# Start-up steps of both attention layers reordered: first block's keys and values projected ahead of its queries on TensorE, ScalarE and GpSimd, with semaphore housekeeping in setup

A Trainium2 kernel in raw Bass, reviewed for correctness before it was run.

## The reference

~~~python
import numpy as np
import jax
import jax.numpy as jnp
def _softmax(x, axis=-1):
    return jax.nn.softmax(x, axis=axis)
def _gelu(x):
    return jax.nn.gelu(x, approximate=True)
def _silu(x):
    return jax.nn.silu(x)
def _sigmoid(x):
    return jax.nn.sigmoid(x)
def _layernorm(x, axis=-1, eps=1e-05):
    m = jnp.mean(x, axis=axis, keepdims=True)
    v = jnp.var(x, axis=axis, keepdims=True)
    return (x - m) / jnp.sqrt(v + eps)
def _scatter_add(tgt, idx, src, axis=0):
    return tgt.at[idx].add(src)
def _segment_sum(src, seg, n):
    return jax.ops.segment_sum(src, seg, n)
kernel_name = 'mk_flamingo_gated_d2_seqx_r8_6703db'
def setup_inputs(seed: int=0):
    np.random.seed(seed)
    _w = jnp.asarray
    def _rec_inputs():
        import jax
        import jax.numpy as jnp
        _rk = jax.random.key(seed)
        x = -0.0002928 + 1 * jax.random.normal(jax.random.fold_in(_rk, 1), (32, 128, 128), jnp.float32)
        _lenS = 128 - jax.random.randint(jax.random.fold_in(_rk, 7), (32,), 0, max(1, 128 // 4) + 1, jnp.int32)
        _lenS2 = 120 - jax.random.randint(jax.random.fold_in(_rk, 8), (32,), 0, max(1, 120 // 4) + 1, jnp.int32)
        _ctx_1024P = jax.random.normal(jax.random.fold_in(_rk, 11), (32, 16, 128), jnp.float32)
        _ctx_1024c = jax.random.dirichlet(jax.random.fold_in(_rk, 511), 0.3 * jnp.ones((16,), jnp.float32), (32, 120))
        _ctx_1024t = jnp.einsum('bsk,bkd->bsd', _ctx_1024c, _ctx_1024P)
        _ctx_1024t = _ctx_1024t * jax.lax.rsqrt(jnp.mean(jnp.square(_ctx_1024t)) + 1e-12) * 0.953939
        ctx_1024 = -1.39393e-06 + 0.999914 * (_ctx_1024t + 0.3 * jax.random.normal(jax.random.fold_in(_rk, 611), (32, 120, 128), jnp.float32))
        fside_BxSxS2_0 = -1.47943e-05 + 1.00017 * jax.random.normal(jax.random.fold_in(_rk, 13), (32, 128, 120), jnp.float32)
        _validS = jnp.arange(128)[None, :] < _lenS[:, None]
        _validS2 = jnp.arange(120)[None, :] < _lenS2[:, None]
        _causal = jnp.tril(jnp.ones((128, 128), dtype=bool))
        mask_1x1xSxS2_bk0 = jnp.logical_not(jnp.broadcast_to(_validS2[0:1, None, None, :], (1, 1, 128, 120)))
        mask_BxS2_bf0 = jnp.logical_not(jnp.ones((32, 120), dtype=bool))
        _g = jax.random.normal(jax.random.fold_in(_rk, 9001), (2, 2), jnp.float32)
        _g = jnp.sign(_g) * jnp.maximum(jnp.abs(_g), 1.0) + (_g == 0) * 1.0
        g_xattn = _g[0]
        g_ffn = _g[1]
        return (x, ctx_1024, fside_BxSxS2_0, mask_1x1xSxS2_bk0, mask_BxS2_bf0, g_xattn, g_ffn)
    x, ctx_1024, fside_BxSxS2_0, mask_1x1xSxS2_bk0, mask_BxS2_bf0, g_xattn, g_ffn = _rec_inputs()
    def _L0_xattn_setup():
        import jax, jax.numpy as jnp
        import numpy as np
        D_MODEL = 128
        H = 16
        DK = D_MODEL // H
        B, S = (2, 256)
        NEG = -1000000000.0
        key = jax.random.key(seed)
        ks = jax.random.split(key, 7)
        scale = 1.0 / np.sqrt(D_MODEL)
        inp = {'q': jax.random.normal(ks[0], (B, S, D_MODEL), jnp.float32), 'k': jax.random.normal(ks[1], (B, S, D_MODEL), jnp.float32), 'v': jax.random.normal(ks[2], (B, S, D_MODEL), jnp.float32), 'mask': jnp.tril(jnp.ones((S, S), dtype=bool))[None, None, :, :], 'w_q': jax.random.normal(ks[3], (D_MODEL, D_MODEL), jnp.float32) * scale, 'w_k': jax.random.normal(ks[4], (D_MODEL, D_MODEL), jnp.float32) * scale, 'w_v': jax.random.normal(ks[5], (D_MODEL, D_MODEL), jnp.float32) * scale, 'w_o': jax.random.normal(ks[6], (D_MODEL, D_MODEL), jnp.float32) * scale}
        return inp
    _L0_xattn_all = _L0_xattn_setup()
    _L0_xattn_in = {k: v for k, v in _L0_xattn_all.items() if k in ('w_q', 'w_k', 'w_v', 'w_o')}
    del _L0_xattn_all
    def _L0_ffn_setup():
        import jax, jax.numpy as jnp
        import numpy as np
        E = 64
        K = 6
        CAP = 64
        ROUTE_SCALE = 1.0
        key = jax.random.key(seed)
        ks = jax.random.split(key, 9)
        B, S, D, I = (2, 128, 128, 88)
        SI = 2 * I
        s = 0.02
        return {'x': jax.random.normal(ks[0], (B, S, D), jnp.float32), 'gate_w': jax.random.normal(ks[1], (E, D), jnp.float32) * s, 'gate_b': jnp.zeros((E,), jnp.float32), 'w1': jax.random.normal(ks[2], (E, I, D), jnp.float32) * s, 'w2': jax.random.normal(ks[3], (E, D, I), jnp.float32) * s, 'w3': jax.random.normal(ks[4], (E, I, D), jnp.float32) * s, 'ws1': jax.random.normal(ks[5], (SI, D), jnp.float32) * s, 'ws2': jax.random.normal(ks[6], (D, SI), jnp.float32) * s, 'ws3': jax.random.normal(ks[7], (SI, D), jnp.float32) * s}
    _L0_ffn_all = _L0_ffn_setup()
    _L0_ffn_in = {k: v for k, v in _L0_ffn_all.items() if k in ('gate_w', 'gate_b', 'w1', 'w2', 'w3', 'ws1', 'ws2', 'ws3')}
    del _L0_ffn_all
    def _L1_xattn_setup():
        import jax, jax.numpy as jnp
        import numpy as np
        key = jax.random.key(seed)
        ks = jax.random.split(key, 8)
        B, T, D, H = (4, 256, 128, 16)
        s_in = float(np.sqrt(2.0 / (D + 3 * D)))
        s_out = float(np.sqrt(2.0 / (D + D)))
        return {'query': jax.random.normal(ks[0], (B, T, D), jnp.float32), 'key': jax.random.normal(ks[1], (B, T, D), jnp.float32), 'value': jax.random.normal(ks[2], (B, T, D), jnp.float32), 'attention_bias': jax.random.normal(ks[3], (B, T, T), jnp.float32), 'in_proj_weight': jax.random.normal(ks[4], (3 * D, D), jnp.float32) * s_in, 'in_proj_bias': jnp.zeros((3 * D,), jnp.float32), 'out_w': jax.random.normal(ks[5], (D, D), jnp.float32) * s_out, 'out_b': jnp.zeros((D,), jnp.float32), 'head_scales': jnp.ones((H,), jnp.float32) + 0.1 * jax.random.normal(ks[6], (H,), jnp.float32), 'key_padding_mask': jnp.zeros((B, T), bool)}
    _L1_xattn_all = _L1_xattn_setup()
    _L1_xattn_in = {k: v for k, v in _L1_xattn_all.items() if k in ('in_proj_weight', 'in_proj_bias', 'out_w', 'out_b', 'head_scales')}
    del _L1_xattn_all
    def _L1_ffn_setup():
        import jax, jax.numpy as jnp
        import numpy as np
        from math import ceil
        CAPACITY_FACTOR = 2.0
        MIN_CAPACITY = 4
        key = jax.random.key(seed)
        ks = jax.random.split(key, 4)
        B, S, D, Di, E = (4, 256, 128, 512, 8)
        x = jax.random.normal(ks[0], (B, S, D), dtype=jnp.float32)
        Wr = jax.random.normal(ks[1], (D, E), dtype=jnp.float32) * D ** (-0.5)
        W1 = jax.random.normal(ks[2], (E, D, Di), dtype=jnp.float32) * D ** (-0.5)
        b1 = jnp.zeros((E, Di), dtype=jnp.float32)
        W2 = jax.random.normal(ks[3], (E, Di, D), dtype=jnp.float32) * Di ** (-0.5)
        b2 = jnp.zeros((E, D), dtype=jnp.float32)
        return {'x': x, 'Wr': Wr, 'W1': W1, 'b1': b1, 'W2': W2, 'b2': b2}
    _L1_ffn_all = _L1_ffn_setup()
    _L1_ffn_in = {k: v for k, v in _L1_ffn_all.items() if k in ('Wr', 'W1', 'b1', 'W2', 'b2')}
    del _L1_ffn_all
    return {'x': x, 'ctx_1024': ctx_1024, 'fside_BxSxS2_0': fside_BxSxS2_0, 'mask_1x1xSxS2_bk0': mask_1x1xSxS2_bk0, 'mask_BxS2_bf0': mask_BxS2_bf0, 'g_xattn': g_xattn, 'g_ffn': g_ffn, 'L0_xattn_w_q': _L0_xattn_in['w_q'], 'L0_xattn_w_k': _L0_xattn_in['w_k'], 'L0_xattn_w_v': _L0_xattn_in['w_v'], 'L0_xattn_w_o': _L0_xattn_in['w_o'], 'L0_ffn_gate_w': _L0_ffn_in['gate_w'], 'L0_ffn_gate_b': _L0_ffn_in['gate_b'], 'L0_ffn_w1': _L0_ffn_in['w1'], 'L0_ffn_w2': _L0_ffn_in['w2'], 'L0_ffn_w3': _L0_ffn_in['w3'], 'L0_ffn_ws1': _L0_ffn_in['ws1'], 'L0_ffn_ws2': _L0_ffn_in['ws2'], 'L0_ffn_ws3': _L0_ffn_in['ws3'], 'L1_xattn_in_proj_weight': _L1_xattn_in['in_proj_weight'], 'L1_xattn_in_proj_bias': _L1_xattn_in['in_proj_bias'], 'L1_xattn_out_w': _L1_xattn_in['out_w'], 'L1_xattn_out_b': _L1_xattn_in['out_b'], 'L1_xattn_head_scales': _L1_xattn_in['head_scales'], 'L1_ffn_Wr': _L1_ffn_in['Wr'], 'L1_ffn_W1': _L1_ffn_in['W1'], 'L1_ffn_b1': _L1_ffn_in['b1'], 'L1_ffn_W2': _L1_ffn_in['W2'], 'L1_ffn_b2': _L1_ffn_in['b2']}
def reference(x, ctx_1024, fside_BxSxS2_0, mask_1x1xSxS2_bk0, mask_BxS2_bf0, g_xattn, g_ffn, L0_xattn_w_q, L0_xattn_w_k, L0_xattn_w_v, L0_xattn_w_o, L0_ffn_gate_w, L0_ffn_gate_b, L0_ffn_w1, L0_ffn_w2, L0_ffn_w3, L0_ffn_ws1, L0_ffn_ws2, L0_ffn_ws3, L1_xattn_in_proj_weight, L1_xattn_in_proj_bias, L1_xattn_out_w, L1_xattn_out_b, L1_xattn_head_scales, L1_ffn_Wr, L1_ffn_W1, L1_ffn_b1, L1_ffn_W2, L1_ffn_b2):
    import jax
    import jax.numpy as jnp
    def _L0_xattn_ref(q, k, v, mask, w_q, w_k, w_v, w_o):
        import jax, jax.numpy as jnp
        import numpy as np
        D_MODEL = 128
        H = 16
        DK = D_MODEL // H
        B, S = (2, 256)
        NEG = -1000000000.0
        query = q @ w_q.T
        key_ = k @ w_k.T
        value = v @ w_v.T
        def split(x):
            return x.reshape(x.shape[0], x.shape[1], H, DK).transpose(0, 2, 1, 3)
        qh, kh, vh = (split(query), split(key_), split(value))
        scores = jnp.einsum('bhqd,bhkd->bhqk', qh, kh) / jnp.sqrt(jnp.float32(DK))
        scores = jnp.where(mask, scores, NEG)
        attn = jax.nn.softmax(scores, axis=-1)
        out = jnp.einsum('bhqk,bhkd->bhqd', attn, vh)
        out = out.transpose(0, 2, 1, 3).reshape(out.shape[0], -1, H * DK)
        return out @ w_o.T
    def _L0_ffn_ref(x, gate_w, gate_b, w1, w2, w3, ws1, ws2, ws3):
        import jax, jax.numpy as jnp
        import numpy as np
        E = 64
        K = 6
        CAP = 64
        ROUTE_SCALE = 1.0
        shape = x.shape
        D = shape[-1]
        xf = x.reshape(-1, D)
        T = xf.shape[0]
        scores = jax.nn.softmax(xf @ gate_w.T, axis=-1)
        _, idx = jax.lax.top_k(scores + gate_b, K)
        weights = jnp.take_along_axis(scores, idx, axis=1) * ROUTE_SCALE
        flat_e = idx.reshape(-1)
        order = jnp.argsort(flat_e)
        se = flat_e[order]
        counts = jnp.bincount(flat_e, length=E)
        starts = jnp.cumsum(counts) - counts
        pos = jnp.arange(T * K) - starts[se]
        tok = order // K
        xb = jnp.zeros((E, CAP, D), xf.dtype).at[se, pos].set(xf[tok], mode='drop')
        h = jax.nn.silu(jnp.einsum('ecd,eid->eci', xb, w1)) * jnp.einsum('ecd,eid->eci', xb, w3)
        yb = jnp.einsum('eci,edi->ecd', h, w2)
        valid = (pos < CAP).astype(xf.dtype)
        contrib = yb[se, jnp.minimum(pos, CAP - 1)]
        wf = weights.reshape(-1)[order] * valid
        y = jnp.zeros_like(xf).at[tok].add(contrib * wf[:, None])
        z = jax.nn.silu(xf @ ws1.T) * (xf @ ws3.T) @ ws2.T
        return (y + z).reshape(shape)
    def _L1_xattn_ref(query, key, value, attention_bias, in_proj_weight, in_proj_bias, out_w, out_b, head_scales, key_padding_mask):
        import jax, jax.numpy as jnp
        import numpy as np
        B, Tq, D = query.shape
        Tk = key.shape[1]
        H = head_scales.shape[0]
        hd = D // H
        scaling = 1.0 / np.sqrt(hd)
        qw, kw, vw = jnp.split(in_proj_weight, 3, axis=0)
        qb, kb, vb = jnp.split(in_proj_bias, 3)
        q = (query @ qw.T + qb).reshape(B, Tq, H, hd).transpose(0, 2, 1, 3)
        k = (key @ kw.T + kb).reshape(B, Tk, H, hd).transpose(0, 2, 1, 3)
        v = (value @ vw.T + vb).reshape(B, Tk, H, hd).transpose(0, 2, 1, 3)
        scores = jnp.einsum('bhqd,bhkd->bhqk', q, k) * scaling
        scores = scores + attention_bias[:, None, :, :]
        scores = jnp.where(key_padding_mask[:, None, None, :], -jnp.inf, scores)
        attn = jax.nn.softmax(scores, axis=-1)
        out = jnp.einsum('bhqk,bhkd->bhqd', attn, v)
        out = out * head_scales[None, :, None, None]
        out = out.transpose(0, 2, 1, 3).reshape(B, Tq, D)
        return out @ out_w.T + out_b
    def _L1_ffn_ref(x, Wr, W1, b1, W2, b2):
        import jax, jax.numpy as jnp
        import numpy as np
        from math import ceil
        CAPACITY_FACTOR = 2.0
        MIN_CAPACITY = 4
        B, S, D = x.shape
        E = Wr.shape[1]
        N = B * S
        k = max(MIN_CAPACITY, ceil(N * CAPACITY_FACTOR / E))
        xt = x.reshape(N, D)
        scores = jax.nn.softmax(xt @ Wr, axis=-1)
        G, idx = jax.lax.top_k(scores.T, k)
        X_in = xt[idx]
        h = jax.nn.gelu(jnp.einsum('ekd,edh->ekh', X_in, W1) + b1[:, None, :], approximate=False)
        X_e = jnp.einsum('ekh,ehd->ekd', h, W2) + b2[:, None, :]
        contrib = (G[..., None] * X_e).reshape(E * k, D)
        out = jnp.zeros((N, D), dtype=x.dtype).at[idx.reshape(-1)].add(contrib)
        return out.reshape(B, S, D)
    x = x + jnp.tanh(g_xattn[0]) * _L0_xattn_ref(_layernorm(x, axis=-1), ctx_1024, ctx_1024, mask_1x1xSxS2_bk0, L0_xattn_w_q, L0_xattn_w_k, L0_xattn_w_v, L0_xattn_w_o)
    x = x + jnp.tanh(g_ffn[0]) * _L0_ffn_ref(_layernorm(x, axis=-1), L0_ffn_gate_w, L0_ffn_gate_b, L0_ffn_w1, L0_ffn_w2, L0_ffn_w3, L0_ffn_ws1, L0_ffn_ws2, L0_ffn_ws3)
    x = x + jnp.tanh(g_xattn[1]) * _L1_xattn_ref(_layernorm(x, axis=-1), ctx_1024, ctx_1024, fside_BxSxS2_0, L1_xattn_in_proj_weight, L1_xattn_in_proj_bias, L1_xattn_out_w, L1_xattn_out_b, L1_xattn_head_scales, mask_BxS2_bf0)
    x = x + jnp.tanh(g_ffn[1]) * _L1_ffn_ref(_layernorm(x, axis=-1), L1_ffn_Wr, L1_ffn_W1, L1_ffn_b1, L1_ffn_W2, L1_ffn_b2)
    return x
_drawn_inputs = setup_inputs
def setup_inputs(seed=0):
    import zlib
    import numpy as np
    out = dict(_drawn_inputs(seed))
    spreads = {'g_ffn': (-1.0, 0.6),
     'L0_ffn_gate_b': (0.0, 0.8),
     'L1_xattn_in_proj_bias': (0.0, 0.1),
     'L1_xattn_out_b': (0.0, 0.1),
     'L1_ffn_b1': (0.0, 0.417),
     'L1_ffn_b2': (0.0, 0.277)}
    factors = {'L0_ffn_gate_w': 8.0,
     'L0_ffn_w1': 8.0,
     'L0_ffn_w2': 8.0,
     'L0_ffn_w3': 8.0,
     'L0_ffn_ws1': 7.472,
     'L0_ffn_ws2': 6.972,
     'L0_ffn_ws3': 7.069,
     'L1_xattn_head_scales': 3.999}
    for name, (base, spread) in spreads.items():
        noise = np.random.default_rng([zlib.crc32(name.encode()), seed]).standard_normal(out[name].shape)
        drawn = base * np.exp(spread * noise) if base else spread * noise
        out[name] = jnp.asarray(drawn.astype(out[name].dtype))
    for name, factor in factors.items():
        out[name] = (out[name] * factor).astype(out[name].dtype)
    return out
~~~

## The kernel before

This version passed the check below.

Parts that the change does not touch are left out, as marked.

~~~python
from contextlib import ExitStack
import concourse.bass as bass
from concourse import mybir
F32 = mybir.dt.float32
BF16 = mybir.dt.bfloat16
F32R = mybir.dt.float32r
U32 = mybir.dt.uint32
I32 = mybir.dt.int32
U8 = mybir.dt.uint8
ALU = mybir.AluOpType
ACT = mybir.ActivationFunctionType
AX = mybir.AxisListType
B, S, D = 32, 128, 128
KV = 120
H, DK = 16, 8
G = 4
N = B * S
E0, K0, CAP, I0 = 64, 6, 64, 88
SI = 2 * I0
E1, I1 = 8, 512
K1 = N * 2 // E1
EPS = 1e-5
NEG = -1e9
FAR = -1e30
BIG = 3.0e38
UNROLL = 4
AHEAD, BEHIND = 4, 4
LOOP_FROM, LOOP_TO = 8, 28
BIAS_AT = 6
# ... lines 30 to 60 left out
class Apart:
    set_up = None
    @classmethod
    def wait(cls, eng, event, value):
        if not isinstance(value, int) or value > 0:
            if not isinstance(value, int):
                eng.lower_val(value)
            eng.wait_ge(cls.set_up, 1)
# ... lines 69 to 79 left out
def on(i, offset):
    if isinstance(i, int):
        return i + offset if 0 <= i + offset < B else None
    return i + offset
def with_ones(v):
    return v.rearrange("p v g (r x) -> p (v g r) x", x=48)
def draining(i, ahead=0):
    return isinstance(i, int) and i >= B + 1 - ahead
def at(tile, b):
    if isinstance(b, int):
        return tile[:, b, :]
    return tile[:, bass.ds(b, 1), :].rearrange("p o d -> p (o d)")
def row(dram, b):
    if isinstance(b, int):
        return dram[b]
    return dram[bass.ds(b, 1)].rearrange("o p d -> (o p) d")
def at_col(tile, b):
    if isinstance(b, int):
        return tile[:, b:b + 1]
    return tile[:, bass.ds(b, 1)]
def by_group(x):
    return x.rearrange("p (d j r) -> p r j d", j=G, r=G)
def grouped(x):
    return x.rearrange("p (r j d) -> p r j d", r=G, j=G)
def setup_block(nc, t, d, sem, ps):
    loaded, gates = (sem(x) for x in ("weights_loaded", "gates_ready"))
    t.ctx_loaded = sem("ctx_loaded_0")
    consts = t.constants = sem("constants_step")
    t.tokens_loaded, t.rest_loaded = sem("tokens_loaded"), sem("rest_loaded")
    numbered, slots_made = sem("slots_numbered"), sem("slot_numbers_made")
    consts_made, perm_made, permuted = (sem(x) for x in ("key_masks_made", "order_made", "biases_ordered"))
    first = [
        (t.graw, d.graw.partition_broadcast(128)), (t.mask_u8, d.mask0),
        (t.wq_in[0], d.wqT0), (t.wk_in[0], d.wkT0), (t.qkvb, d.qkvb), (t.wvT[0], d.wvT0), (t.woT[0], d.woT0),
        (t.gateT, d.gateT),
    ]
    t.later = later = [
        (t.gb, d.gb.partition_broadcast(128)), (t.outb, d.outb.partition_broadcast(128)), (t.wq_in[1], d.wqT1), (t.wk_in[1], d.wkT1), (t.padT_u8, d.padT), (t.pad_u8, d.pad.partition_broadcast(128)),
        (t.wvT[1], d.wvT1), (t.woT[1], d.woT1), (t.wrT, d.wrT), (t.hs, d.hs),
        (t.ws13T[:, 0:128], d.ws13T[:, 0:128]), (t.ws13T[:, 128:256], d.ws13T[:, SI:SI + 128]),
        (t.ws13T[:, 256:320], d.ws13T[:, 128:192]), (t.ws13T[:, 320:368], d.ws13T[:, SI + 128:2 * SI]),
        (t.ws2T[0:I0, 0, :], d.ws2T[:, 0, :]), (t.ws2T[I0:128, 0, :], d.ws2T[0:128 - I0, 1, :]),
        (t.ws2T[0:SI - 128, 1, :], d.ws2T[128 - I0:I0, 1, :]),
    ]
    t.rest_count = 16 * len(later)
    n_first = 16 * (1 + len(first))
    def tokens(q):
        return t.X[:, 4 * q:4 * q + 4, :], d.x[4 * q:4 * q + 4].rearrange("b p d -> p b d")
    with nc.Block() as block:
        @block.sync
        def _(sp):
            tile, src = tokens(0)
            sp.dma_start(tile, src).then_inc(loaded, 16)
            for tile, src in first:
                sp.dma_start(tile[:], src).then_inc(loaded, 16)
            sp.dma_start(t.ctx[:, 0, :], d.ctxT[0]).then_inc(t.ctx_loaded, 16)
            sp.sem_inc(Apart.set_up, 1)
            sp.wait_ge(loaded, n_first)
        @block.tensor
        def _(pe):
            pe.wait_ge(perm_made, 1)
            nc.tensor.matmul(ps[0][:, 0:2], t.perm[:], t.qkvb[:, 0:2], start=True, stop=True).then_inc(permuted, 1)
        @block.gpsimd
        def _(pool):
            c = Steps(pool, consts, 0, 0)
            select = lambda out, op, fill, base, pattern, cm: c.then(nc.gpsimd.affine_select(
                out=out, in_=out, compare_op=op, fill=fill, base=base, pattern=pattern, channel_multiplier=cm))
            for tile in (t.ident, t.identb):
                c.then(nc.gpsimd.memset(tile[:], 0.0))
                select(tile[:], ALU.not_equal, 1.0, 0, [[-1, 128]], 1)
            c.then(nc.gpsimd.memset(t.kmask4[:], 1.0))
            select(t.kmask4[:], ALU.is_ge, 0.0, 0, [[-DK, G], [-32, G]], 1)
            nc.gpsimd.affine_select(out=t.kmask4[:], in_=t.kmask4[:], compare_op=ALU.is_ge, fill=0.0, base=DK - 1,
                                    pattern=[[DK, G], [32, G]], channel_multiplier=-1).then_inc(consts_made, 1)
            c.then(nc.gpsimd.memset(t.minus_half[:], -0.5))
            nc.gpsimd.iota(t.iota_s[:], pattern=[[1, K1]], base=0, channel_multiplier=0).then_inc(numbered, 1)
            c.then(nc.gpsimd.memset(t.zeros[:], 0.0))
            t.consts_made = c.k
            t.value_bias_made, t.out_bias_made = 5, 11
        @block.scalar
        def _(act):
            act.wait_ge(numbered, 1)
            nc.scalar.activation(t.slotno[:], t.iota_s[:], ACT.Copy).then_inc(slots_made, 1)
            act.wait_ge(loaded, n_first)
            nc.scalar.activation(t.gate[:], t.graw[:], ACT.Tanh).then_inc(gates, 1)
            for q in range(1, 8):
                tile, src = tokens(q)
                act.dma_start(tile, src).then_inc(t.tokens_loaded, 16)
        @block.vector
        def _(dve):
            c = Chain(dve)
            c.then(nc.vector.memset(t.Vb[:], 0.0))
            c.then(nc.vector.memset(with_ones(t.Vb[:])[:, :, DK:DK + 1], 1.0))
            dve.wait_ge(loaded, n_first)
            c.then(nc.vector.tensor_scalar(t.mask0[:], t.mask_u8[:], NEG, -NEG, ALU.mult, ALU.add))
            c.then(nc.vector.tensor_copy(t.mask_f[:], t.mask_u8[:]))
            c.then(nc.vector.tensor_reduce(t.rowany[:], t.mask_f[:], AX.X, ALU.max))
            dve.wait_ge(consts_made, 1)
            c.then(nc.vector.tensor_reduce(t.kmask[:], t.kmask4[:], AX.X, ALU.add))
            c.then(nc.vector.tensor_copy(grouped(t.wqT[0][:]), by_group(t.wq_in[0][:])))
            c.then(nc.vector.tensor_copy(grouped(t.wkT[0][:]), by_group(t.wk_in[0][:])))
            nc.vector.tensor_copy(grouped(t.perm[:]), by_group(t.ident[:])).then_inc(perm_made, 1)
            dve.wait_ge(permuted, 1)
            c.then(nc.vector.tensor_copy(t.qkb[:], ps[0][:, 0:2]))
            c.then(nc.vector.tensor_scalar(t.qbs[:], t.qkb[:, 0:1], -DK ** -0.5, None, ALU.mult))
            dve.wait_ge(gates, 1)
            c.end()
def attention_block(nc, L, t, d, sem_, ps):
    def sem(name):
        return sem_(f"{name}_{L}")
    ev = Named()
    ev.ctx_loaded = t.ctx_loaded if L == 0 else sem("ctx_loaded")
    ev.rows_stored = sem("rows_stored")
    ev.stats1 = sem("stats1")
    ev.xn = sem("xn")
    ev.xT = sem("xT")
    ev.xTc = sem("xTc")
    ev.qkv = sem("qkv")
    ev.q_kept = sem("q_kept")
    ev.k_heads = sem("k_heads")
    ev.k_kept = sem("k_kept")
    ev.v_kept = sem("v_kept")
    ev.scores = sem("scores")
    ev.mins = sem("mins")
    ev.exped = sem("exped")
# ... lines 205 to 228 left out
    else:
# ... lines 230 to 238 left out
        ev.sums_cleared = sem("sums_cleared")
    wq, wk, wv, wo = t.wqT[L], t.wkT[L], t.wvT[L], t.woT[L]
    sc_w = E0 if L == 0 else E1
    M, PV, TB, SC = ps[0], ps[1], ps[2:4], ps[4:8]
    xT_ps, xT2_ps = M[:, 0:S], M[:, S:2 * S]
    q_ps, k_ps, v_ps = M[:, 0:S], M[:, S:S + KV], M[0:KV, S + KV:S + KV + D]
    lg_ps = M[:, S + KV + D:S + KV + D + sc_w]
    pv_ps, o_ps = PV[:, 0:2 * S], PV[:, 2 * S:2 * S + D]
# ... lines 247 to 249 left out
    def used(eng, event, value):
        if not isinstance(value, int) or value > 0:
            eng.wait_ge(event, value)
    def heads(bank):
        return bank[:, 0:G * KV].rearrange("p (j k) -> p j k", j=G)
    with nc.Block() as block:
        @block.sync
        def _(sp):
            def load(b, u):
                Apart.wait(sp, ev.ctx_loaded, b * 16)
                used(sp, ev.qkv, b - 1)
                sp.dma_start(t.ctx[:, u, :], row(d.ctxT, b)).then_inc(ev.ctx_loaded, 16)
            def clear_choices(b):
                sp.dma_start(row(d.choices, b), t.zeros[:]).then_inc(ev.cleared, 16)
# ... lines 264 to 283 left out
            def step(i, k):
                starting = isinstance(i, int) and i < 0
                if L == 1 and on(i, 4) is not None and not starting:
                    load_choices(on(i, 4), k % 2)
                if on(i, 3) is not None:
                    if L == 1 or not isinstance(i, int) or on(i, 3) >= 1:
                        load(on(i, 3), (k + 1) % 2)
                    if L == 1:
# ... lines 292 to 310 left out
        def _(pe):
# ... lines 312 to 314 left out
            def transpose_x2(b, v):
                pe.wait_ge(ev.xn2, b + 1)
                nc.tensor.transpose(xT2_ps, t.payload[:, v, 0:D], t.ident[:]).then_inc(ev.xT2, 1)
            def project(b, u):
                pe.wait_ge(ev.xTc, b + 1)
                pe.wait_ge(ev.ctx_loaded, 16 * (b + 1))
                nc.tensor.matmul(q_ps, wq[:], t.xnT[:, u, :], start=True, stop=True)
                nc.tensor.matmul(k_ps, wk[:], t.ctx[:, u, :], start=True, stop=True)
                nc.tensor.matmul(v_ps, t.ctx[:, u, :], wv[:], start=True, stop=True).then_inc(ev.qkv, 1)
            def logits(b, u):
                router = t.gateT if L == 0 else t.wrT
                nc.tensor.matmul(lg_ps, t.xT2[:, u, :], router[:], start=True, stop=True).then_inc(ev.logits, 1)
            def biases(b, u, r):
                if L == 1:
                    pe.wait_ge(ev.bias_parts, b + 1)
                used(pe, ev.exped, G * (b - 1) + r + 1)
                parts = [t.mask0[:]] if L == 0 else [t.bp[:, u, x, :] for x in range(2)]
                for x, part in enumerate(parts):
                    nc.tensor.matmul(heads(SC[r]), t.identb[:] if L == 0 else t.identr[:], part.unsqueeze(1).broadcast_to([S, G, KV]),
                                     start=(x == 0), stop=False)
            def scores(b, u):
                Apart.wait(pe, ev.q_kept, b + 1)
                Apart.wait(pe, ev.k_heads, b + 1)
                for r in range(G):
                    rows = slice(32 * r, 32 * r + 32)
                    nc.tensor.matmul(heads(SC[r]), t.qf[rows, u, :], t.Km[rows, u, :, :],
                                     start=False, stop=True).then_inc(ev.scores, 1)
            def turn(b, r):
                pe.wait_ge(ev.exped, G * b + r + 1)
                if L == 1:
                    if r == 0:
                        used(pe, ev.pt_act, b)
                    elif r == 2:
                        pe.wait_ge(ev.pt_dve, 3 * b + 1)
                    else:
                        used(pe, ev.pt_dve, 3 * (b - 1) + (3 if r == 1 else 5))
                elif r < 2:
                    used(pe, ev.pt_act, 2 * (b - 1) + r + 1)
                else:
# ... lines 354 to 357 left out
            def values(b, v, r):
                if L == 1 and r == 2:
                    pe.wait_ge(ev.pt_act, b + 1)
                elif L == 1:
                    pe.wait_ge(ev.pt_dve, 3 * b + min(r, 2) + 1)
                elif r < 2:
                    pe.wait_ge(ev.pt_dve, 2 * b + r + 1)
                else:
                    pe.wait_ge(ev.pt_act, 2 * b + r - 1)
                if r == 0:
                    used(pe, ev.resid, b)
                    Apart.wait(pe, ev.v_kept, b + 1)
                for j in range(G):
                    mm = nc.tensor.matmul(pv_ps[32 * j:32 * j + 32, S * (r // 2):S * (r // 2) + S],
                                          t.Vb[0:KV, v, 2 * j + r // 2, 32 * (r % 2):32 * (r % 2) + 32],
                                          t.PT[0:KV, r, S * j:S * j + S], start=(r % 2 == 0), stop=(r % 2 == 1),
                                          skip_group_check=True)
                mm.then_inc(ev.pv, 1)
            def project_out(b, u):
                pe.wait_ge(ev.out, b + 1)
                if L == 0 and isinstance(b, int) and b == BIAS_AT:
                    pe.wait_ge(t.constants, t.consts_made + t.value_bias_made)
                    nc.tensor.matmul(bias_ps, t.wq_in[1][:], t.woT[1][:], start=True, stop=True)
                nc.tensor.matmul(o_ps, t.oT[:, u, :], wo[:], start=True, stop=True).then_inc(ev.proj, 1)
            def step(i, k):
                u, w = k % 2, (k + 1) % 2
                here, before, after = on(i, 0), on(i, -1), on(i, 1)
                if before is not None:
                    turn(before, 3)
                if on(i, -4) is not None:
                    pe.wait_ge(ev.xT2c, on(i, -4) + 1)
                if after is not None:
                    project(after, w)
                if on(i, -4) is not None:
                    logits(on(i, -4), u)
                if before is not None:
                    values(before, (k + 3) % 4, 0)
                    values(before, (k + 3) % 4, 1)
                    values(before, (k + 3) % 4, 2)
                if here is not None:
                    turn(here, 0)
                if after is not None:
                    biases(after, w, 0)
                if before is not None:
                    values(before, (k + 3) % 4, 3)
                if here is not None:
                    turn(here, 1)
                if after is not None:
                    biases(after, w, 1)
                    used(pe, ev.v_kept, after + 1)
                if on(i, -4) is not None:
                    pe.wait_ge(ev.rexp, on(i, -4) + 1)
# ... lines 410 to 413 left out
                if here is not None:
                    turn(here, 2)
                if after is not None:
                    biases(after, w, 2)
                if before is not None:
                    project_out(before, w)
                if after is not None:
                    biases(after, w, 3)
                    scores(after, w)
            pipelined(pe, step)
        @block.scalar
        def _(act):
            def keep_projections(b, u, v):
                act.wait_ge(ev.qkv, b + 1)
                if on_logits(b) is not None:
                    act.wait_ge(ev.negmax, on_logits(b) + 1)
                used(act, ev.k_heads, b - 1)
                used(act, ev.scores, G * (b - 1))
                qb, kb = (0.0, 0.0) if L == 0 else (t.qbs[:], t.qkb[:, 1:2])
                nc.scalar.activation(t.Kf[:, u, :], k_ps, ACT.Identity, bias=kb).then_inc(ev.k_kept, 1)
                nc.scalar.activation(t.qf[:, u, :], q_ps, ACT.Identity, bias=qb,
                                     scale=-DK ** -0.5).then_inc(ev.q_kept, 1)
                used(act, ev.pv, G * (b - 3))
                nc.scalar.activation(
                    t.Vb[0:KV, v, :, :].rearrange("p g (r x) -> p g r x", x=48)[:, :, :, 0:DK],
                    v_ps.rearrange("p (g r d) -> p g r d", g=2 * G, r=2), ACT.Copy).then_inc(ev.v_kept, 1)
            def on_logits(b):
                return b - 5 if not isinstance(b, int) or b >= 5 else None
            def exponentials(b, r):
                act.wait_ge(ev.mins, G * b + r + 1)
                used(act, ev.turned, G * (b - 1) + r + 1)
                for j in range(G):
                    e = nc.scalar.activation(t.P[:, r, j, :], heads(SC[r])[:, j, :], ACT.Exp,
                                             bias=t.mx[:, G * r + j:G * r + j + 1], scale=-1.0)
                e.then_inc(ev.exped, 1)
            def keep_turned(b, r):
                if L == 0:
                    act.wait_ge(ev.turned, G * b + r + 1)
                    used(act, ev.pv, G * (b - 1) + r + 1)
                    nc.scalar.activation(t.PT[0:KV, r, :], TB[r % 2][0:KV, :], ACT.Copy).then_inc(ev.pt_act, 1)
                else:
                    Apart.wait(act, ev.turned, G * b + r + 1)
                    Apart.wait(act, ev.pv, G * (b - 1) + r + 1)
                    nc.scalar.activation(t.PT[0:KV, r, :], TB[r % 2][0:KV, :], ACT.Copy,
                                         scale=at_col(t.kept, b)).then_inc(ev.pt_act, 1)
            def copy_x(b, u):
                act.wait_ge(ev.xT, b + 1)
                used(act, ev.qkv, b - 1)
                nc.scalar.activation(t.xnT[:, u, :], xT_ps, ACT.Copy).then_inc(ev.xTc, 1)
            def copy_x2(b, u):
                used(act, ev.logits, b - 1)
                if L == 0:
                    used(act, ev.xkept, b - 1)
                nc.scalar.activation(t.xT2[:, u, :], xT2_ps, ACT.Copy).then_inc(ev.xT2c, 1)
            def router_exp(b, u):
                act.wait_ge(ev.negmax, b + 1)
                used(act, ev.payload, b - 1)
                if L == 0:
                    used(act, ev.shares, b - 1)
                nc.scalar.activation(t.ex[:, u, 0:sc_w], lg_ps, ACT.Exp, bias=t.negmax[:, u, :],
                                     accum_out=t.exsum[:, u, :]).then_inc(ev.rexp, 1)
            def step(i, k):
                u, w = k % 2, (k + 1) % 2
                here = on(i, 0)
                if L == 0 and on(i, -1) is not None:
                    keep_turned(on(i, -1), 3)
                if here is not None:
                    exponentials(here, 0)
                    exponentials(here, 1)
                if on(i, 1) is not None:
                    keep_projections(on(i, 1), w, (k + 1) % 4)
                if on(i, -4) is not None:
                    router_exp(on(i, -4), u)
                if here is not None:
                    exponentials(here, 2)
                    exponentials(here, 3)
                    keep_turned(here, 2)
                if on(i, -3) is not None:
                    act.wait_ge(ev.xT2, on(i, -3) + 1)
                if on(i, 2) is not None:
                    copy_x(on(i, 2), u)
                if on(i, -3) is not None:
                    copy_x2(on(i, -3), w)
            pipelined(act, step)
        @block.gpsimd
        def _(pool):
# ... lines 500 to 522 left out
            def split_bias(m, u):
                Apart.wait(pool, ev.bias_loaded, 16 * (m + 1))
                Apart.wait(pool, ev.scores, G * (m - 1))
                c = Steps(pool, ev.p0, 2, m)
                c.then(nc.gpsimd.tensor_tensor(t.fb2[:, 0, :], at(t.padfar_rows, m), t.fb[:, u, :], ALU.subtract),
                       apart=True)
                c.then(nc.gpsimd.tensor_copy(t.bp[:, u, 0, :], t.fb2[:, 0, :]))
                nc.gpsimd.tensor_tensor(t.bp[:, u, 1, :], t.fb2[:, 0, :], t.bp[:, u, 0, :],
                                        ALU.subtract).then_inc(ev.bias_parts, 1)
                c.end()
            def head_keys(n, w):
                pool.wait_ge(ev.k_kept, n + 1)
                used(pool, ev.scores, G * (n - 1))
                nc.gpsimd.tensor_tensor(t.Km[:, w, :, :], t.Kf[:, w, :].unsqueeze(1).broadcast_to([D, G, KV]),
                                        t.kmask[:].unsqueeze(2).broadcast_to([D, G, KV]),
                                        ALU.mult).then_inc(ev.k_heads, 1)
# ... lines 539 to 551 left out
            def keep_choice(p, u, v):
                pool.wait_ge(ev.sel, p + 1)
                nc.gpsimd.tensor_tensor(t.payload[:, v, D:D + E0], t.ex[:, u, :],
                                        t.exrec[:, u, :].broadcast_to([128, E0]), ALU.mult).then_inc(ev.shares, 1)
                dst = t.selall[:, :, p:p + 1] if isinstance(p, int) else t.selall[:, :, bass.ds(p, 1)]
                nc.gpsimd.tensor_copy(dst.rearrange("p e o -> p (e o)"), t.sel[:, u, :]).then_inc(ev.sel_kept, 1)
            def keep_xT(p, u):
# ... lines 559 to 608 left out
                    float(-2 * N), None, ALU.add))
            def clear_fetched(q):
                const.then(nc.gpsimd.memset(t.xp[:, 8 * q:8 * q + 8, :], 0.0))
            def for_later(i):
                if i in (0, 1, 2, 3):
                    if i == 0:
                        second_weights()
                    padding(i)
                elif i == 4:
                    gated_bias()
                    tile_masks()
                elif i == 5:
                    expert_masks()
                elif i == 6:
                    tile_numbers()
                    clear_fetched(0)
                elif i == 7:
                    clear_fetched(1)
            def start_step(i, u, w, k):
                if i == -3:
                    split_bias(0, 0)
                if i == -1:
                    head_keys(0, 0)
                    split_bias(1, 1)
                if i == 0:
                    head_keys(1, 1)
                    rstd(2, 0, 0, ev.stats1, ev.p1)
                if i == 1:
                    head_keys(2, 0)
                if on(i, 3) is not None:
                    expert_sum(on(i, 3), w)
                if on(i, 2) is not None:
                    add_out_bias(on(i, 2))
                if i >= 0:
                    split_bias(on(i, 2), u)
                if on(i, 3) is not None and i != -1:
                    rstd(on(i, 3), w, 0, ev.stats1, ev.p1)
                if on(i, -1) is not None:
                    rstd(on(i, -1), w, 1, ev.stats2, ev.p2, (k + 3) % 4)
            def step(i, k):
                u, w = k % 2, (k + 1) % 2
                if L == 1 and isinstance(i, int) and i <= 1:
                    start_step(i, u, w, k)
                    return
                if L == 0 and on(i, -4) is not None:
                    keep_xT(on(i, -4), u)
                if L == 1 and on(i, 3) is not None:
                    expert_sum(on(i, 3), w)
                if L == 1 and on(i, 2) is not None:
                    add_out_bias(on(i, 2))
                    split_bias(on(i, 2), u)
                if on(i, 1) is not None:
                    head_keys(on(i, 1), w)
                if on(i, 3) is not None:
                    rstd(on(i, 3), w, 0, ev.stats1, ev.p1)
                if L == 0 and not draining(i) and on(i, -2) is not None:
                    rstd(on(i, -2), u, 1, ev.stats2, ev.p2, (k + 2) % 4)
                if L == 0 and not draining(i) and on(i, -5) is not None:
                    keep_choice(on(i, -5), w, (k + 3) % 4)
                if (L == 1 or draining(i, 1)) and on(i, -1) is not None:
                    rstd(on(i, -1), w, 1, ev.stats2, ev.p2, (k + 3) % 4)
                if draining(i, 1) and L == 0 and on(i, -4) is not None:
                    keep_choice(on(i, -4), u, k)
                if L == 0 and isinstance(i, int):
                    for_later(i)
            pipelined(pool, step)
        @block.vector
        def _(dve):
            ve = nc.vector
            def first_stats(b, k, event, c):
                used(dve, event, b)
                if k == 1 or L == 0:
                    used(dve, ev.xn if k == 0 else ev.xn2, b - 1)
                c.note(ve.bn_stats(t.st[:, k, :], at(t.X, b)))
            def last_stats(u, k, event, c):
                c.settle(apart=True)
                ve.bn_aggr(t.mv[:, k, u, :], t.st[:, k, :]).then_inc(event, 1)
            def stats(b, u, k, event, c):
# ... lines 687 to 700 left out
            def head_min(i, r):
                dve.wait_ge(ev.scores, G * i + r + 1)
                ve.tensor_reduce(t.mx[:, G * r:G * r + G], heads(SC[r]), AX.X, ALU.min).then_inc(ev.mins, 1)
            def keep_turned(i, r):
                dve.wait_ge(ev.turned, G * i + r + 1)
                used(dve, ev.pv, G * (i - 1) + r + 1)
# ... lines 707 to 715 left out
            def invert_sums(c):
                c.settle()
                c.note(ve.reciprocal(t.rsum[:].unsqueeze(2), sixteen(t.ov)[:, :, DK:DK + 1]))
            def divide(c):
                c.settle()
                c.note(ve.tensor_tensor(t.on[:].rearrange("p (g d) -> p g d", d=DK), sixteen(t.ov)[:, :, 0:DK],
                                        t.rsum[:].unsqueeze(2).broadcast_to([128, 16, DK]), ALU.mult))
            def turn_back(p, u, c):
                c.settle()
# ... lines 725 to 728 left out
            def residual(p, u):
                dve.wait_ge(ev.proj, p + 1)
                if L == 1:
                    dve.wait_ge(ev.outb, p + 1)
                elif isinstance(p, int) and p == BIAS_AT:
                    dve.wait_ge(t.constants, t.consts_made + t.out_bias_made)
                    ve.scalar_tensor_tensor(t.outbg[:], bias_ps, t.gate[:, 2:3], t.outbg[:], ALU.mult, ALU.add)
# ... lines 736 to 740 left out
            def router_max(p, u):
                dve.wait_ge(ev.logits, p + 1)
                ve.tensor_reduce(t.negmax[:, u, :], lg_ps, AX.X, ALU.max, negate=True).then_inc(ev.negmax, 1)
            def router_invert(p, u, c):
                dve.wait_ge(ev.rexp, p + 1)
# ... lines 746 to 754 left out
            def fence0(c):
                c.settle(apart=True)
                c.note(ve.memset(t.top8[:, K0:8], BIG))
            def mark0(p, c):
                c.settle(apart=True)
                c.note(ve.match_replace(t.marked[:], t.top8[:], t.biased[:], BIG))
            def choose0(p, u, c):
# ... lines 762 to 768 left out
            def router1(p, u, v, c):
                c.settle()
                c.then(ve.tensor_scalar(t.payload[:, v, D:PAY1], t.ex[:, u, 0:E1], t.exrec[:, u, :], None, ALU.mult))
                dst = t.scores1[:, :, p:p + 1] if isinstance(p, int) else t.scores1[:, :, bass.ds(p, 1)]
                ve.tensor_copy(dst.rearrange("p e o -> p (e o)"), t.payload[:, v, D:PAY1]).then_inc(ev.payload, 1)
            def first_step(i, k):
# ... lines 775 to 789 left out
                if here is not None:
                    keep_turned(here, 0)
                if s5 is not None:
                    mark0(chosen, s5)
# ... lines 794 to 799 left out
                if s0 is not None:
                    if isinstance(i, int) and i == 1:
                        dve.wait_ge(t.tokens_loaded, 16 * 7)
                    first_stats(on(i, 3), 0, ev.stats1, s0)
# ... lines 804 to 893 left out
def experts0_block(nc, t, d, sem, ps):
    T4 = 4
    NB = B // T4
    GE = 8
    NG = E0 // GE
    NK = E0 // 2
# ... lines 900 to 915 left out
    CUM = ps[7], ps[5], ps[4], ps[6]
    FIRST = ps[3][:, 0:E0 // 4]
    Z, Y, TP, PICK = ps[4], ps[5], ps[6], ps[7]
    LISTS = 3
    REST, UP = SI - 128, 64
# ... lines 921 to 938 left out
    with nc.Block(no_gpsimd_drain=True) as block:
# ... lines 940 to 980 left out
        def _(pe):
# ... lines 982 to 999 left out
            def hidden(b, c):
# ... lines 1001 to 1009 left out
                mm.then_inc(s_h, 1)
            def project(b):
                if b == 0:
                    pe.wait_ge(l_cumb, 3)
# ... lines 1014 to 1055 left out
            pe.wait_ge(l_count, 4)
            nc.tensor.matmul(FIRST, t.earlier[:], t.tile_count[:], start=True, stop=True).then_inc(l_first, 1)
            hidden(0, 0)
            picks(0)
# ... lines 1060 to 1083 left out
        def _(act):
# ... lines 1085 to 1095 left out
            for g in range(NG):
                act.wait_ge(r_T, g + 1)
                if g >= 2:
                    act.wait_ge(r_h, g - 1)
                nc.scalar.activation(t.xpT[:, g % 2, :], TP[:, :], ACT.Copy).then_inc(r_Tc, 1)
                n = last_uses[g]
                act.wait_ge(r_h, g + 1)
# ... lines 1103 to 1109 left out
        def _(dve):
# ... lines 1111 to 1165 left out
            def weights_and_rows(g):
# ... lines 1167 to 1177 left out
                ve.tensor_scalar(t.place_row[:, 4 * g:4 * g + 4], t.place_rowf[:, 4 * g:4 * g + 4],
                                 float(K0 * 2 * N - 1), None, ALU.add).then_inc(l_row, 1)
            def scale(g):
                dve.wait_ge(r_y, g + 1)
                if g >= 2:
# ... lines 1183 to 1227 left out
BASE = 512.0
PHASE_STEPS = (3, 4, 4, 4)
def digit_steps(p):
    return [4.0 ** (PHASE_STEPS[p] - 1 - j) * BASE ** -p for j in range(PHASE_STEPS[p])]
def choice_block(nc, t, d, sem, ps):
# ... lines 1233 to 1236 left out
    NSTEPS = sum(PHASE_STEPS)
    GT, EQ, SUMS = ps[2], ps[3], ps[4]
    with nc.Block() as block:
        @block.tensor
        def _(pe):
# ... lines 1242 to 1245 left out
            for n in range(NSTEPS):
                pe.wait_ge(k_cnt, 3 * (n + 1))
                nc.tensor.matmul(ps[1][:, 0:3], t.same_b[:], t.cnt_b[:], start=True, stop=True).then_inc(k_sum, 1)
            pe.wait_ge(moves_made, 5)
            for n, (bank, marks) in enumerate(((GT, t.gt), (EQ, t.eq))):
# ... lines 1251 to 1257 left out
            nc.tensor.matmul(SUMS[:, 0:2], t.same[:], t.cnt[:, 0:2], start=True, stop=True)
            nc.tensor.matmul(SUMS[:, 2:6], t.earlier[:], t.cnt[:], start=True, stop=True).then_inc(summed, 1)
        @block.gpsimd
        def _(pool):
# ... lines 1262 to 1341 left out
def experts1_block(nc, t, d, sem, ps):
    NT = K1 // 128
    C1 = I1 // 128
    HALF = NT // 2
    PARTS = 4
    BP = B // PARTS
# ... lines 1348 to 1367 left out
    HB, Y, TB = ps[0:4], ps[4:6], ps[6:8]
# ... lines 1369 to 1375 left out
    with nc.Block() as block:
# ... lines 1377 to 1407 left out
        def _(pe):
            def pick(e, k, copied=0):
# ... lines 1410 to 1415 left out
                nc.tensor.matmul(TB[k % 2][:, 0:129], t.oh[:, 128 * k:128 * k + 128], t.counts_lo[:, e, :],
                                 start=False, stop=True).then_inc(ev.picked, 1)
            def turn(e):
                pe.wait_ge(ev.gathered[e % 2], gathers(e))
                pe.wait_ge(ev.counted, NT * (e + 2) if e < 2 else min(NT * (e + 3), NT * E1))
# ... lines 1421 to 1425 left out
            def hidden(e, s):
# ... lines 1427 to 1429 left out
                for c in range(C1):
                    later(pe, ev.gelu, 8 * e + 4 * s + c - 3)
                    nc.tensor.matmul(HB[c][:, :], t.w1x[:, e % 2, 128 * c:128 * c + 128],
                                     t.xgT[:, e % 2, 512 * s:512 * s + 512], start=True, stop=True).then_inc(ev.hidden, 1)
            def out(e, s):
                pe.wait_ge(ev.gelu, 8 * e + 4 * s + 4)
# ... lines 1436 to 1463 left out
        def _(act):
            def copy(e):
                for s in range(2):
                    act.wait_ge(ev.turned, 2 * e + s + 1)
                    later(act, ev.hidden, 8 * (e - 1))
                    nc.scalar.activation(t.xgT[:, e % 2, 512 * s:512 * s + 512], TB[s][:, :],
                                         ACT.Copy).then_inc(ev.turned_copied, 1)
            def gelu(e, s):
                for c in range(C1):
                    act.wait_ge(ev.hidden, 8 * e + 4 * s + c + 1)
                    later(act, ev.out, 2 * e + s - 1)
                    nc.scalar.activation(t.ge[:, s, c, :], HB[c][:, :], ACT.Gelu,
                                         bias=t.b1x[:, e % 2, c:c + 1]).then_inc(ev.gelu, 1)
            copy(0)
            for e in range(E1):
# ... lines 1479 to 1509 left out
        def _(dve):
# ... lines 1511 to 1537 left out
            def gates(e):
# ... lines 1539 to 1541 left out
                dve.wait_ge(ev.gate_ready, e + 1)
            def scale(e, s):
                st = Steps(dve, ev.v_y, 2, e)
                st.k = s
# ... lines 1546 to 1582 left out
def flamingo_kernel(nc, **dram):
# ... lines 1584 to 1614 left out
    d.rows0 = nc.dram_tensor("token_rows0", [B, S, PAY0], F32, kind="Internal").ap()
    d.rows0_flat = d.rows0.rearrange("b s w -> (b s) w")
    d.choices = nc.dram_tensor("choice_rows", [B, S, K0 * D], F32, kind="Internal").ap()
    d.choices_flat = d.choices.rearrange("b s (k d) -> (b s k) d", d=D)
    d.sums = nc.dram_tensor("expert_sums", [B, S, E1 * D], F32, kind="Internal").ap()
    d.sums_flat = d.sums.rearrange("b s (e d) -> (b s e) d", d=D)
    d.rows = nc.dram_tensor("token_rows", [B, S, PAY1], F32, kind="Internal").ap()
    d.rows_flat = d.rows.rearrange("b s w -> (b s) w")
    with ExitStack() as ctx:
        def sem(name):
            return ctx.enter_context(nc.semaphore(name))
# ... lines 1626 to 1629 left out
        def tile(where, name, shape, dt, partitions=128):
            return where.enter_context(nc.sbuf_tensor(name, [partitions] + shape, dt))
# ... lines 1632 to 1646 left out
        ps = [ctx.enter_context(nc.psum_tensor(f"bank{k}", [128, 512], F32)) for k in range(8)]
# ... lines 1648 to 1827 left out
def kernel(**inputs):
# ... lines 1829 to 1834 left out
    args = {k: nc.dram_tensor(f"in_{k}", a.shape, _mybir.dt.from_np(a.dtype), kind="ExternalInput").ap()
            for k, a in arrays.items()}
    args["out"] = nc.dram_tensor("out_0", (B, S, D), _mybir.dt.float32, kind="ExternalOutput").ap()
# ... lines 1838 to 1841 left out
~~~

## The change

The first batch's keys and values depend only on the context, not on the layer norm, so they can be projected while the normalised tokens are still being made. TensorE and ScalarE get a hand-ordered `start_step` for steps up to 0: keys, values and score biases first, then the token transpose, then queries and scores, with batch 1's work fitted between batch 0's exponentials. GpSimd builds the first masked keys two steps earlier to match. One new semaphore, `first_keys`, carries the early hand-off in both layers, and the never-awaited `slots_made` is dropped.

~~~diff
--- before.py
+++ after.py
@@ -105,9 +105,10 @@
     loaded, gates = (sem(x) for x in ("weights_loaded", "gates_ready"))
     t.ctx_loaded = sem("ctx_loaded_0")
     consts = t.constants = sem("constants_step")
     t.tokens_loaded, t.rest_loaded = sem("tokens_loaded"), sem("rest_loaded")
-    numbered, slots_made = sem("slots_numbered"), sem("slot_numbers_made")
+    numbered = sem("slots_numbered")
+    t.first_keys = sem("first_keys_and_values")
     consts_made, perm_made, permuted = (sem(x) for x in ("key_masks_made", "order_made", "biases_ordered"))
     first = [
         (t.graw, d.graw.partition_broadcast(128)), (t.mask_u8, d.mask0),
         (t.wq_in[0], d.wqT0), (t.wk_in[0], d.wkT0), (t.qkvb, d.qkvb), (t.wvT[0], d.wvT0), (t.woT[0], d.woT0),
@@ -158,9 +159,9 @@
             t.value_bias_made, t.out_bias_made = 5, 11
         @block.scalar
         def _(act):
             act.wait_ge(numbered, 1)
-            nc.scalar.activation(t.slotno[:], t.iota_s[:], ACT.Copy).then_inc(slots_made, 1)
+            nc.scalar.activation(t.slotno[:], t.iota_s[:], ACT.Copy)
             act.wait_ge(loaded, n_first)
             nc.scalar.activation(t.gate[:], t.graw[:], ACT.Tanh).then_inc(gates, 1)
             for q in range(1, 8):
                 tile, src = tokens(q)
@@ -378,11 +379,45 @@
                 if L == 0 and isinstance(b, int) and b == BIAS_AT:
                     pe.wait_ge(t.constants, t.consts_made + t.value_bias_made)
                     nc.tensor.matmul(bias_ps, t.wq_in[1][:], t.woT[1][:], start=True, stop=True)
                 nc.tensor.matmul(o_ps, t.oT[:, u, :], wo[:], start=True, stop=True).then_inc(ev.proj, 1)
+            def first_keys():
+                pe.wait_ge(ev.ctx_loaded, 16)
+                nc.tensor.matmul(k_ps, wk[:], t.ctx[:, 0, :], start=True, stop=True)
+                nc.tensor.matmul(v_ps, t.ctx[:, 0, :], wv[:], start=True, stop=True).then_inc(t.first_keys, 1)
+            def first_queries():
+                pe.wait_ge(ev.xTc, 1)
+                nc.tensor.matmul(q_ps, wq[:], t.xnT[:, 0, :], start=True, stop=True).then_inc(ev.qkv, 1)
+            def start_step(i):
+                if i == -2:
+                    first_keys()
+                    for r in range(G):
+                        biases(0, 0, r)
+                    pe.wait_ge(ev.k_kept, 1)
+                    pe.wait_ge(ev.v_kept, 1)
+                    transpose_x(0, 0)
+                elif i == -1:
+                    first_queries()
+                    scores(0, 0)
+                    transpose_x(1, 1)
+                elif i == 0:
+                    turn(0, 0)
+                    biases(1, 1, 0)
+                    project(1, 1)
+                    turn(0, 1)
+                    biases(1, 1, 1)
+                    pe.wait_ge(ev.v_kept, 2)
+                    transpose_x(2, 0)
+                    turn(0, 2)
+                    biases(1, 1, 2)
+                    biases(1, 1, 3)
+                    scores(1, 1)
             def step(i, k):
                 u, w = k % 2, (k + 1) % 2
                 here, before, after = on(i, 0), on(i, -1), on(i, 1)
+                if isinstance(i, int) and i <= 0:
+                    start_step(i)
+                    return
                 if before is not None:
                     turn(before, 3)
                 if on(i, -4) is not None:
                     pe.wait_ge(ev.xT2c, on(i, -4) + 1)
@@ -436,8 +471,34 @@
                 used(act, ev.pv, G * (b - 3))
                 nc.scalar.activation(
                     t.Vb[0:KV, v, :, :].rearrange("p g (r x) -> p g r x", x=48)[:, :, :, 0:DK],
                     v_ps.rearrange("p (g r d) -> p g r d", g=2 * G, r=2), ACT.Copy).then_inc(ev.v_kept, 1)
+            def keep_first_keys():
+                act.wait_ge(t.first_keys, L + 1)
+                nc.scalar.activation(t.Kf[:, 0, :], k_ps, ACT.Identity,
+                                     bias=0.0 if L == 0 else t.qkb[:, 1:2]).then_inc(ev.k_kept, 1)
+                nc.scalar.activation(
+                    t.Vb[0:KV, 0, :, :].rearrange("p g (r x) -> p g r x", x=48)[:, :, :, 0:DK],
+                    v_ps.rearrange("p (g r d) -> p g r d", g=2 * G, r=2), ACT.Copy).then_inc(ev.v_kept, 1)
+            def keep_first_queries():
+                act.wait_ge(ev.qkv, 1)
+                nc.scalar.activation(t.qf[:, 0, :], q_ps, ACT.Identity, bias=0.0 if L == 0 else t.qbs[:],
+                                     scale=-DK ** -0.5).then_inc(ev.q_kept, 1)
+            def start_step(i):
+                if i == -2:
+                    keep_first_keys()
+                    copy_x(0, 0)
+                elif i == -1:
+                    keep_first_queries()
+                elif i == 0:
+                    exponentials(0, 0)
+                    copy_x(1, 1)
+                    exponentials(0, 1)
+                    keep_projections(1, 1, 1)
+                    exponentials(0, 2)
+                    exponentials(0, 3)
+                    keep_turned(0, 2)
+                    copy_x(2, 0)
             def on_logits(b):
                 return b - 5 if not isinstance(b, int) or b >= 5 else None
             def exponentials(b, r):
                 act.wait_ge(ev.mins, G * b + r + 1)
@@ -474,8 +535,11 @@
                                      accum_out=t.exsum[:, u, :]).then_inc(ev.rexp, 1)
             def step(i, k):
                 u, w = k % 2, (k + 1) % 2
                 here = on(i, 0)
+                if isinstance(i, int) and i <= 0:
+                    start_step(i)
+                    return
                 if L == 0 and on(i, -1) is not None:
                     keep_turned(on(i, -1), 3)
                 if here is not None:
                     exponentials(here, 0)
@@ -626,10 +690,10 @@
                     clear_fetched(1)
             def start_step(i, u, w, k):
                 if i == -3:
                     split_bias(0, 0)
+                    head_keys(0, 0)
                 if i == -1:
-                    head_keys(0, 0)
                     split_bias(1, 1)
                 if i == 0:
                     head_keys(1, 1)
                     rstd(2, 0, 0, ev.stats1, ev.p1)
@@ -656,12 +720,14 @@
                     expert_sum(on(i, 3), w)
                 if L == 1 and on(i, 2) is not None:
                     add_out_bias(on(i, 2))
                     split_bias(on(i, 2), u)
-                if on(i, 1) is not None:
+                if on(i, 1) is not None and not (isinstance(i, int) and i == -1):
                     head_keys(on(i, 1), w)
                 if on(i, 3) is not None:
                     rstd(on(i, 3), w, 0, ev.stats1, ev.p1)
+                if isinstance(i, int) and i == -3:
+                    head_keys(0, 0)
                 if L == 0 and not draining(i) and on(i, -2) is not None:
                     rstd(on(i, -2), u, 1, ev.stats2, ev.p2, (k + 2) % 4)
                 if L == 0 and not draining(i) and on(i, -5) is not None:
                     keep_choice(on(i, -5), w, (k + 3) % 4)
~~~

## The check

The check is the build for the chip, then a run in the instruction-level simulator with its race detector on. The run must end, and the outputs must be finite and agree with the reference within bounds. The ways it can end:

A. it passes
B. a data race: two accesses to the same memory (SBUF, PSUM or DRAM) that nothing orders, a PSUM bank conflict among them
C. a semaphore race: a wait that different increments can meet, or an increment or clear that is not ordered with a wait and can change what the wait sees
D. deadlock or hang: instructions wait on each other for ever, whether the build finds the cycle, the simulator stops, or the run times out
E. NaN or inf turns up in an output or on the way
F. wrong values: finite, but they differ from the reference by more than the check allows
G. a read of memory that was never written or still holds another tile's data, or an access out of bounds
H. the build refuses the kernel: no space, an operand or instruction that the hardware rules do not allow, or a check of the builder such as low-precision accumulation
I. the chip stops the program with an error

## The review, before the run

**Bank `ps[0]` (M), the greatest risk.** `xT_ps`, `q_ps`, `k_ps` and `v_ps` share this one bank. The PSUM page of the Trainium skill says that two engines on one bank and quadrant collide even at different columns, so TensorE and ScalarE must strictly alternate.

1. TensorE writes k and v and increments `t.first_keys`. ScalarE waits `t.first_keys, L + 1` and reads both.
2. TensorE waits `k_kept` 1 and `v_kept` 1, then runs `transpose_x(0, 0)`. `copy_x(0, 0)` waits `xT` 1.
3. `first_queries` waits `xTc` 1. `keep_first_queries` waits `qkv` 1.
4. `scores(0, 0)` waits `q_kept` 1, and `transpose_x(1, 1)` comes after it. `copy_x(1, 1)` waits `xT` 2.
5. `project(1, 1)` waits `xTc` 2. `keep_projections(1, 1, 1)` waits `qkv` 2.
6. TensorE waits `v_kept` 2, then runs `transpose_x(2, 0)`. Step 1's `project` waits `xTc` 3.

No overlap remains. Logits and the second transposes do not exist before step 1. Each projection is a single start/stop matmul, so clearing the bank's written-bits harms no open group.

**Score banks.** `biases(0, 0, r)` opens the four groups in `ps[4:8]`, and `scores(0, 0)` closes them one step later. Everything between goes to M. `biases(1, 1, r)` waits `exped` r+1, which follows both the minimum and the exponential of that bank.

**Semaphore totals.** For batch 0, `qkv`, `k_kept`, `q_kept`, `v_kept`, `xT`, `xTc` and `k_heads` each still rise by one, and `scores` by four. `first_keys` reaches 1 in layer 0 and 2 in layer 1, matching `L + 1`. Each has one producing engine.

**Context reuse.** `load(2)` overwrites slot 0 after `qkv` 1. That increment now sits on the q matmul, issued after the k and v matmuls that read the slot. `ctx_loaded` 16 comes from setup in layer 0 and from SP's step -3 in layer 1.

**SBUF slots.**
- `Kf` slot 0 is rewritten for batch 2 after `k_heads` 1.
- `qf` slot 0 is rewritten after `scores` 4.
- `xnT` slot 0 is rewritten after `qkv` 1.
- `Vb` slot 0 matches `values(before, (k + 3) % 4, …)` at k=1.
- Biases and scales match `keep_projections` in both layers.

**GpSimd.** In layer 0, `head_keys(0, 0)` runs at -3 and is skipped at -1; batch 1 follows at 0. In layer 1 it moves from -1 to -3 inside `start_step`. Each batch is handled once. A register-valued `i` keeps the old path, because both new tests ask `isinstance(i, int)`.

**Deadlock.**
- `head_keys(0, 0)` blocks GpSimd before layer 1's first `rstd`. It needs only ScalarE's first instruction and TensorE's k/v matmuls, which need only the context load. None needs `xn`.
- TensorE then needs `bias_parts` 1, already issued by `split_bias(0, 0)` ahead of `head_keys`.
- At step 0, `copy_x(1, 1)` sits between two exponentials. It needs `transpose_x(1, 1)` and so `xn` 2, which the old order already required before `scores(0)`.
- `project(1, 1)` now follows `turn(0, 0)`, which needs only `exped` 1.
- Layer 1's `rstd(2)` still follows `head_keys(1, 1)`, and `k_kept` 2 already lay behind `exponentials(0, 1)`. No cycle is added.

**Setup.** `slots_made` was local and nothing waited on it, so removing its increment removes no ordering. `slotno` rests on the block boundary as before. The semaphore count is unchanged.

**Build and numerics.** The same operand forms are used, and three waits before one TensorE instruction already occur in `step`. The arithmetic is unchanged.

**Least trusted place.** The start of layer 1: ScalarE writes `Kf` and `Vb`, and GpSimd writes `Km`, earlier than before, after an expert block built with `no_gpsimd_drain=True`, and SP's start-up order is partly unseen. The printed part of that expert block names none of `Kf`, `Vb` and `Km`, which makes an unordered leftover unlikely.

A 86%, B 4%, C 2%, D 4%, E 0.5%, F 1.5%, G 1%, H 0.7%, I 0.3%

Forecast: A.

## The result

The version passed the check. It also gave the right result on a Trainium2 chip.

## Which parts matter

Each of these was run through the same check:

- the change without its part at lines 440 to 478 (from `def on_logits(b):`) of the kernel before: deadlocked ("DeadlockException: Deadlock detected! / simulate(): machine quiescent with 23 timeline(s) still parked — deadlock: /   core 0 I-174: parked on SemWait { wait: SyncWait { sync_type: semaphore, id: 123, ant_name: Some("qkv_0"), wait_mode: sem_ge_imm, wait_value: Some(1), wait_reg: None }, receive_overhead_ns: 0 }")

## Why

The version passed the check and gave the right result on a chip. One run left out a part, and it deadlocked.

**The order of TensorE and ScalarE at the start (decided by that run).** TensorE's new order at step -2 is `first_keys()`, the four `biases(0, 0, r)`, `pe.wait_ge(ev.k_kept, 1)`, `pe.wait_ge(ev.v_kept, 1)`, then `transpose_x(0, 0)`. ScalarE's matching order is `keep_first_keys()`, then `copy_x(0, 0)`. So `k_kept` and `v_kept` are raised before ScalarE waits for `xT`.

Without the ScalarE part, its old step order stands. `copy_x(0, …)` comes at step -2 and waits for `xT` 1. `keep_projections(0, …)`, which raises `k_kept`, comes later, at step -1. TensorE stands at `k_kept` 1 with the transpose that raises `xT` still behind it. TensorE therefore waits for a later ScalarE instruction, and ScalarE waits for a later TensorE instruction.

The message shows one waiter out of 23, on `qkv_0` at 1. In the changed TensorE order that increment sits on the matmul in `first_queries`, behind the blocked transpose. The message names no engine. By code order ScalarE should stop at `xT` first. The waiter on `qkv` 1 that can be reached is SP's `used(sp, ev.qkv, b - 1)` for batch 2. That reading is an inference.

**Bank `ps[0]`.** Transposes, q, k and v share it, so the two engines must alternate.
- k and v are read after `act.wait_ge(t.first_keys, L + 1)`.
- `transpose_x(0, 0)` follows `v_kept` 1, and q follows `pe.wait_ge(ev.xTc, 1)`.
- `transpose_x(1, 1)` follows `scores(0, 0)`, whose `Apart.wait(pe, ev.q_kept, b + 1)` must hold it behind ScalarE's read of q.
- `project(1, 1)` waits for `xTc` 2, and `transpose_x(2, 0)` follows `pe.wait_ge(ev.v_kept, 2)`.

Issuing `transpose_x(1, 1)` ahead of `scores(0, 0)` would let TensorE write the bank while `keep_first_queries` reads it (not run). The Trainium skill's PSUM page counts that as a collision even at different columns.

**The shared semaphore.** `t.first_keys` is made once in setup and is raised once per layer, reaching 1 and then 2. A fixed wait of 1 would let layer 1's ScalarE through on layer 0's count, whether or not the new k and v exist (not run).

**`qkv` for batch 0.** The increment moved to the q matmul, issued after the k and v matmuls. Value 1 therefore still means that context slot 0 has been read, which is what SP's `load(2)` needs. Left on the v matmul, it would release `keep_first_queries` before q was written (not run).

**`head_keys(0, 0)` on GpSimd.** Layer 0 adds it at step -3 and excludes step -1 by `not (isinstance(i, int) and i == -1)`. Without the exclusion, batch 0 would be built twice. `k_heads` would then run one ahead, and `scores(1, 1)` could start before slot 1 of `Km` was ready (not run).

**Step 0.** ScalarE runs `exponentials(0, 0)`, `copy_x(1, 1)`, `exponentials(0, 1)`, `keep_projections(1, 1, 1)`. TensorE runs `turn(0, 0)` (`exped` 1), `project(1, 1)` (`xTc` 2), `turn(0, 1)` (`exped` 2), then the wait for `v_kept` 2. Each of these waits points to something the other engine issues earlier, so this pair makes no cycle.

**Not settled.** The one wait in the printed part of `Apart.wait` is `eng.wait_ge(cls.set_up, 1)`; lines 69 to 79 after it are left out. That it also waits on the named event is inferred from its arguments and from the clean race check. The GpSimd part, the new semaphore and the removal of `slots_made` were not tried separately.

## On a chip

A simulator pass leaves open whether TensorE and ScalarE ever meet in bank `ps[0]` under real timing, where the Trainium skill's PSUM page says colliding accesses raise an error and give wrong data. Here the chip run gave the right result, which agrees with the waits in the code but is no proof for every timing.

## The review in hindsight

The forecast was right. The step that decided it was walking `ps[0]` in turns between TensorE and ScalarE with a semaphore value at each hand-over, from "TensorE writes k and v and increments `t.first_keys`" to "`transpose_x(2, 0)`". That walk includes the order that was missing in the deadlocked run: `k_kept` and `v_kept` raised before ScalarE waits on `xT`.

There is one real gap. The review says "`scores(0, 0)` waits `q_kept` 1, and `transpose_x(1, 1)` comes after it". That wait goes through `Apart.wait`, whose one printed wait is on `cls.set_up`. The review took the helper at its call signature without saying so. This matters because no other printed wait holds `transpose_x(1, 1)` behind ScalarE's read of q.

The deadlock section could also have said that the TensorE and ScalarE reorders need each other: without the TensorE half nothing raises `t.first_keys` (not run). It lists why no cycle exists but not that half of the change creates one.

## What to carry to other kernels

When one engine's start-up order is rearranged, write its waits and increments beside those of the engine it trades with, in code order: here the new TensorE order deadlocked against ScalarE's old one. Where several results share a PSUM bank, check that the engines take strict turns, since different columns of one bank and quadrant do not prevent a collision. If a semaphore is raised again in each layer and not cleared between them, check that its wait value grows with the layer, as `L + 1` does here.
